# A change to a kernel

A Trainium2 kernel in raw Bass. Each change is traced through the code before it is run; then its result is given, and at the end why.

## The inputs

From the reference program:

~~~python
kernel_name = 'mk_gnn_resnorm_d4_gnn_r8_44db38'
~~~

The reference program's inputs, by name, type and shape:

~~~text
x: float32 [6250, 128]
src: int32 [100000]
dst: int32 [100000]
edge_attr_128: float32 [100000, 128]
edge_type_3: int32 [100000]
edge_weight: float32 [100000]
L0_gnn_u: float32 [64, 128]
L0_gnn_W0: float32 [128, 384]
L0_gnn_b0: float32 [128]
L0_gnn_W1: float32 [128, 128]
L0_gnn_b1: float32 [128]
L0_gnn_W2: float32 [128, 128]
L0_gnn_b2: float32 [128]
L0_gnn_g0: float32 [128]
L0_gnn_bt0: float32 [128]
L0_gnn_g1: float32 [128]
L0_gnn_bt1: float32 [128]
L0_gnn_g2: float32 [128]
L0_gnn_bt2: float32 [128]
L1_gnn_W: float32 [128, 128]
L1_gnn_b: float32 [128]
L2_gnn_Wmsg: float32 [3, 256, 128]
L2_gnn_bmsg: float32 [3, 128]
L2_gnn_Wupd: float32 [256, 128]
L2_gnn_bupd: float32 [128]
L2_gnn_gamma: float32 [128]
L2_gnn_beta: float32 [128]
L3_gnn_W: float32 [128, 128]
L3_gnn_b: float32 [128]
L3_gnn_gamma: float32 [128]
L3_gnn_beta: float32 [128]
~~~

## The kernel

This version passes the check below. Parts that the changes do not touch are left out, as marked.

~~~python
from contextlib import ExitStack
import concourse.bass as bass
from concourse import mybir
ALU = mybir.AluOpType
ACT = mybir.ActivationFunctionType
AX_X = mybir.AxisListType.X
F32 = mybir.dt.float32
BF16 = mybir.dt.bfloat16
I32 = mybir.dt.int32
U32 = mybir.dt.uint32
DVE = mybir.EngineType.DVE
PE = mybir.EngineType.PE
SP = mybir.EngineType.SP
P = 128
N = 6250
E = 100000
D = 128
TYPES = 3
GROUPS = -(-N // P)
# ... lines 20 to 24 left out
CB = 7
ARING = 4
COLS = 784
BATCHES = COLS // CB
ROUNDS = BATCHES // ARING
FULL = E // P
TAIL = E - FULL * P
LEFT = FULL % CB
# ... lines 33 to 38 stand in the diff
BLK_SHIFT = 2
MAXB = (E + (BLK - 1) * GROUPS * GROUPS) // BLK
NBLK = MAXB + P
ZSPAN = 2048
TILES = 258
RING = 6
RR = TILES // RING
# ... lines 46 to 51 stand in the diff
LANE_SETS = RING // 2
PAY = 8
P_ONE, P_TYPE, P_W, P_DST, P_SRC, P_TO = 0, 1, 4, 5, 6, 7
ONE = D
ROW_A = D + PAY
ROW_G = D + 6
AW = D + 5
# ... lines 59 to 61 left out
assert LASTB * LASTP == GROUPS * (GROUPS + 1)
# ... lines 63 to 72 left out
def first_of(i):
    return isinstance(i, int) and i == 0
class Chain:
    def __init__(self, eng, sem):
        self.eng, self.sem, self.n, self.at = eng, sem, 0, None
    def mark(self, ins):
        self.n += 1
        ins.then_inc(self.sem, 1)
        return self.n if self.at is None else self.at + (self.n - self.start)
    def last(self):
        return self.n if self.at is None else self.at + (self.n - self.start)
    def wait(self, value):
        self.eng.wait_ge(self.sem, value)
    def link(self, ins):
        self.wait(self.mark(ins))
    def enter(self, i, per):
        self.start, self.per, self.at = self.n, per, i * per + self.n
    def leave(self, turns):
        assert self.n - self.start == self.per, (self.n - self.start, self.per)
        self.n = self.start + self.per * turns
        self.at = None
def gnn_kernel(nc, x, src, dst, edge_attr, edge_type, edge_weight, u, W0, b0, W1, b1, W2, b2,
               g0, bt0, g1, bt1, g2, bt2, L1W, L1b, Wmsg, bmsg, Wupd, bupd, gam2, bet2,
               W3, b3, gam3, bet3, out):
    with ExitStack() as ctx:
        def sb(name, shape, dt=F32):
            return ctx.enter_context(nc.sbuf_tensor(name, shape, dt))
        def sem(name):
            return ctx.enter_context(nc.semaphore(name))
# ... lines 102 to 106 left out
        key_rows = dram("key_rows", [COLS, P], I16)
        src_rows = dram("src_rows", [COLS, P], BF16)
        last_blocks = dram("last_blocks", [GROUPS, GROUPS + 1], U32)
        X = sb("X", [P, GROUPS, D])
# ... lines 111 to 124 left out
        def listed(k, dt=F32):
            v = B[:, k * COLS:(k + 1) * COLS]
# ... lines 127 to 130 left out
        sg = listed(7).bitcast(BF16).rearrange("p (k c) -> p k c", k=2)
        assert 8 * COLS <= GROUPS * D
        def work(at, n):
            assert at + n <= GROUPS * AW
            return sums_flat[:, at:at + n], at + n
        hot1_f, at = work(0, 2 * GROUPS * HB)
# ... lines 137 to 146 stand in the diff
        junk = junk_f.bitcast(BF16).rearrange("p (j n) -> p j n", j=CB)
        src_bc_f, at = work(at, ARING * CB * P // 2)
        src_bc = src_bc_f.bitcast(BF16).rearrange("p (s n) -> p s n", s=ARING)
        key_t = work(4242, CB * P // 2)[0][0:KROWS].bitcast(I16).rearrange("p (q n) -> p q n", q=CB)
        src_t = work(4242 + CB * P // 2, CB * P // 2)[0][0:KROWS].bitcast(BF16).rearrange("p (q n) -> p q n", q=CB)
        pay8 = pays_raw[:, 0:COLS * PAY].rearrange("p (c w) -> p c w", w=PAY)
# ... lines 153 to 162 left out
        ident = sb("ident", [P, P])
        ident_h = sb("ident_h", [P, P], BF16)
        before = sb("before", [P, P])
        ones = sb("ones", [P, P])
        eps_col = sb("eps_col", [P, 1])
        group_f = pays_raw[:, COLS * PAY:COLS * PAY + 2 * GROUPS * HB].rearrange("p (k g c) -> p k g c", k=2, g=GROUPS)
        assert COLS * PAY + 2 * GROUPS * HB <= TILES * BLK * PAY
        group_e = sb("group_e", [P, 2, GROUPS, HB], BF16)
# ... lines 171 to 179 left out
        base_rows = tables[0:GROUPS, 5 * GROUPS:6 * GROUPS]
        pair_sums = tables[0:PAIR, 6 * GROUPS:8 * GROUPS]
        first_b = sb("first_b", [GROUPS, 2, GROUPS])
# ... lines 183 to 186 left out
        key_bc = pays_raw[:, COLS * PAY:COLS * PAY + ARING * CB * P // 2].bitcast(I16).rearrange(
            "p (s n) -> p s n", s=ARING)
        rank = sb("rank", [P, 2, CB])
        found = sb("found", [P, 2, CB, 2])
        idx_edges = sb("idx_edges", [P, ARING, CB], U32)
        blk_i = sb("blk_i", [P, CB], I32)
        tile_on = B[0:GROUPS, 0:2 * TILES].rearrange("p (k t) -> p k t", k=2)
        tile_f = B[0:1, COLS:COLS + 2 * TILES].rearrange("p (k t) -> p k t", k=2)
# ... lines 195 to 199 left out
        local0 = B[:, 2 * COLS:2 * COLS + TILES]
        away = B[:, 3 * COLS:3 * COLS + 2 * TILES].rearrange("p (k t) -> p k t", k=2)
# ... lines 202 to 227 left out
        ps = ctx.enter_context(nc.psum_tensor("ps", [P, 8, 512], F32))
        lanes_turned = ps[0:LCOLS, 6:8, :].rearrange("p b n -> p (b n)").bitcast(BF16)[:, 0:LTURNS * P].rearrange(
# ... lines 230 to 234 left out
        def bank(b, n=512):
            return ps[:, b, 0:n]
        def banks(b, n):
            return ps[:, b:b + 2, :].rearrange("p b n -> p (b n)")[:, 0:n]
        keys_in, lists_in, x_in, w_in = (sem(s) for s in ("keys_in", "lists_in", "x_in", "w_in"))
        pad_ready, consts, const_chain, lists_chain = (sem(s) for s in (
            "pad_ready", "consts", "const_chain", "lists_chain"))
        zero_done, last_ready, last_out, last_zero = (sem(s) for s in (
            "zero_done", "last_ready", "last_out", "last_zero"))
        chain_sem = sem("vector_chain")
        hot1_ready, hot1_used = sem("hot1_ready"), sem("hot1_used")
        tables_made, tables_turned = sem("tables_made"), sem("tables_turned")
        pays_ready = sem("pays_ready")
        keys_ready, keys_t, src_t_out, rows_made, rows_out = (sem(s) for s in (
# ... lines 249 to 256 stand in the diff
        tile_ready, tile_done, at_ready = sem("tile_ready"), sem("tile_done"), sem("at_ready")
        lanes_chain, lanes_ready = sem("lanes_chain"), sem("lanes_ready")
        rows_in = [sem(f"rows_in{r}") for r in range(RING)]
        kept, hot_ready, products, added = sem("kept"), sem("hot_ready"), sem("products"), sem("added")
        cols_ready, shown, src_hots, gathered, staged = (sem(s) for s in (
            "cols_ready", "shown", "src_hots", "gathered", "staged"))
        sent = [sem(f"sent{r}") for r in range(RING)]
        turned_lanes, lane_rows_made, lane_rows_out = (sem(s) for s in (
            "turned_lanes", "lane_rows_made", "lane_rows_out"))
        prep_in, prep_t, prep_out, bc_done, bc_copied, bias0_done, bias0_out = (sem(s) for s in (
            "prep_in", "prep_t", "prep_out", "bc_done", "bc_copied", "bias0_done", "bias0_out"))
        st = {s: {k: sem(f"{s}_{k}") for k in ks} for s, ks in
              (("mlp0", "ztcmr"), ("mlp1", "mr"), ("mlp2", "mr"), ("x1", "ztr"), ("f1", "ztcmr"), ("g2", "ztcmr"),
               ("h2", "ztcmr"), ("f2", "ztcmr"), ("g3", "zr"), ("f3", "ztcmr"), ("x3", "ztr"))}
        bn_in = sem("bn_in")
        mv_done, sd_done = sem("mv_done"), sem("sd_done")
        bnsd_in, bnsd_out = sem("bnsd_in"), sem("bnsd_out")
        x1_ready, y_ready, y_out = (sem(s) for s in ("x1_ready", "y_ready", "y_out"))
        bn_applied, stats_done, x_normed, sums_zero, sums_zero2 = (sem(s) for s in (
            "bn_applied", "stats_done", "x_normed", "sums_zero", "sums_zero2"))
        xt_done, xt_copied = sem("xt_done"), sem("xt_copied")
        norm_ready, gelu_done, f1_scaled = sem("norm_ready"), sem("gelu_done"), sem("f1_scaled")
        b_normed = sem("b_normed")
        f2_scaled, scaled_b = sem("f2_scaled"), sem("scaled_b")
        deg_ready, deg_sd = sem("deg_ready"), sem("deg_sd")
        loops_ready, y_ready2 = sem("loops_ready"), sem("y_ready2")
        y_scaled, z_scaled = sem("y_scaled"), sem("z_scaled")
        block = ctx.enter_context(nc.Block())
        def tslot(j, base=0):
            return ps[:, base + j // 4, (j % 4) * D:(j % 4 + 1) * D]
# ... lines 287 to 294 left out
            return v.rearrange("(a d) -> a d", a=1)
        def by_group(v):
            return (v[0:(GROUPS - 1) * P, :].rearrange("(g p) d -> p g d", p=P),
                    v[(GROUPS - 1) * P:N, :])
        def main_edges(a):
            return a[0:P * FULL].rearrange("(p c) -> p c", c=FULL)
# ... lines 301 to 306 stand in the diff
            return ps[0:KROWS, 3 + k, 0:CB * P // 2].bitcast(BF16).rearrange("p (q n) -> p q n", q=CB)
        def tile_cols(table, k, i, n=RING):
            return table[0:1, k, bass.ds(i * RING, n)] if k is not None else table[0:1, bass.ds(i * RING, n)]
        def loaded(table, k, i, engine, top):
            return nc.values_load_multi_w_load_instructions(
                tile_cols(table, k, i), engines=[engine], min_val=0, max_val=top,
                skip_runtime_bounds_check_because="the tables hold addresses within their tensors")[1]
        @block.sync
        def _(sp):
# ... lines 316 to 335 left out
            def load_keys(r, a):
                for to, v, n in ((key_bc, key_rows, P), (src_bc, src_rows, P // 2)):
                    sp.dma_start(to[0:n, a, :], v[bass.ds(r * CB, CB), :].rearrange("c n -> (c n)")[None, :].broadcast_to(
# ... lines 339 to 362 left out
            def next_keys(r, a):
                if not first_of(r):
                    sp.wait_ge(ranked, r)
                    sp.sem_inc(issued, 1)
                load_keys(r + (ARING - 1), (a + ARING - 1) % ARING)
            def refill(i, a, n=CB, keys=True):
                sp.wait_ge(scattered[a], i * (16 * CB))
                sp.sem_inc(issued, 1)
# ... lines 371 to 385 left out
            def load_tiles(q):
                table, rows, k = (slots, slot_rows, 0) if q == 0 else (gbuf, node_rows, 1)
                with sp.Fori(0, RR) as i:
                    at = loaded(at_blk, k, i, SP, MAXB)
                    for r in range(RING):
# ... lines 391 to 393 left out
                        sp.dma_start(rows[:, r, :], table[bass.ds(at[r], P), :]).then_inc(rows_in[r], 16)
# ... lines 395 to 397 left out
            for layer in range(1, 4):
                if layer == 2:
                    sp.wait_ge(lane_rows_out, 16)
                    sp.wait_ge(st["f1"]["m"], STEPS)
                    with sp.Fori(0, RR) as i:
                        for r in range(RING):
                            sp.wait_ge(src_hots, i * RING + (TILES - RING + r + 1))
                            sp.sem_inc(issued, 1)
                            sp.dma_start(lane_bc[r // LANE_SETS][:, r % LANE_SETS, :],
                                         lane_rows[bass.ds(i * (RING * BLK) + r * BLK, BLK), :].rearrange(
                                             "c n -> (c n)")[None, :].broadcast_to([P, BLK * P])).then_inc(rows_in[r], 16)
# ... lines 409 to 423 left out
        def _(pool):
# ... lines 425 to 450 left out
            pool.tensor_copy(ident_h[:, :], ident[:, :]).then_inc(consts, 1)
# ... lines 452 to 454 left out
            for t in range(TYPES):
                pool.tensor_scalar(pay8[:, :, P_TYPE + t], type_i, float(t), None, ALU.is_equal).then_inc(pays_ready, 1)
# ... lines 457 to 460 left out
            pool.sem_inc(issued, 1)
            pool.wait_ge(last_out, 32)
            pool.sem_inc(issued, 1)
# ... lines 464 to 468 left out
            pool.sem_inc(issued, 1)
            edges = slots.rearrange("b (k w) -> (b k) w", k=BLK)
            def scatter_edges(i, u, arrived, lanes=(P,) * CB):
                pool.wait_ge(staged_a, i * ARING + (u + 1))
                pool.sem_inc(issued, 1)
                pool.wait_ge(placed, i * ARING + (u + 1))
                pool.sem_inc(issued, 1)
                pool.wait_ge(edge_in[u], arrived)
                pool.sem_inc(issued, 1)
# ... lines 478 to 491 left out
            steps.mark(pool.tensor_tensor(local0[:, :], key_s[:, :, 0, P_SRC], back[:, 0, :], ALU.add))
            lane_f = dst_key[:, :].rearrange("p (t k) -> p t k", k=BLK)
            steps.link(pool.tensor_tensor(lane_f, key_s[:, :, :, P_SRC],
                                          back[:, 0, :, None].broadcast_to([P, TILES, BLK]), ALU.add))
            pool.tensor_copy(lanes[:, :], dst_key[:, :]).then_inc(lanes_ready, 1)
            steps.mark(pool.tensor_scalar(away[:, 0, :], local0[:, :], 0.5, NOWHERE, ALU.is_lt, ALU.mult))
            steps.link(pool.tensor_scalar(away[:, 1, :], local0[:, :], P + 0.5, NOWHERE, ALU.is_gt, ALU.mult))
# ... lines 499 to 501 left out
            for t, by in ((0, -P), (2, P)):
                part = big[:, 2 * GROUPS * D - TILES * BLK:2 * GROUPS * D].rearrange("p (t k) -> p t k", k=BLK)
                steps.link(pool.tensor_scalar(part, key_s[:, :, :, P_TYPE + t], float(by), None, ALU.mult))
# ... lines 505 to 507 left out
            def scatter_blocks(layer):
                with pool.Fori(0, RR) as i:
                    for r in range(RING):
                        pool.wait_ge(staged, i * RING + ((layer - 1) * TILES + 3 + r + 1))
                        pool.sem_inc(issued, 1)
# ... lines 513 to 519 left out
            for i in range(STEPS):
                t = Bt[:, i * STEP:(i + 1) * STEP, :]
                pool.wait_ge(b_normed, (i + 1) * STEP)
                pool.tensor_tensor(t, t, bc[:, 0:1, :].broadcast_to([P, STEP, D]), ALU.mult).then_inc(scaled_b, 1)
                pool.wait_ge(scaled_b, i + 1)
                pool.tensor_tensor(t, t, bc[:, 1:2, :].broadcast_to([P, STEP, D]), ALU.add).then_inc(
                    norm_ready, 1)
            pool.wait_ge(st["f2"]["z"], GROUPS)
            pool.memset(sums_flat, 0.0).then_inc(sums_zero2, 1)
            scatter_blocks(3)
        W_LOADS = 1 + 3 + 2 * TYPES + 1 + 1 + 13 + VECTORS
        @block.scalar
        def _(act):
            act.sem_inc(staged, 3)
# ... lines 534 to 542 stand in the diff
            def turn_nodes(i, js):
                for j in js:
                    g = i * STEP + j
                    act.copy(zr[:, j, :], X[:, bass.ds(g, 1), :].rearrange("p a d -> p (a d)")).then_inc(
                        prep_in, 1)
                    act.wait_ge(xt_done, g + 1)
                    act.copy(A[:, bass.ds(g * D, D)], bank(7, D)).then_inc(xt_copied, 1)
            act.wait_ge(keys_t, 2)
            act.copy(src_t, turned_keys(0)).then_inc(src_t_out, 1)
# ... lines 552 to 556 left out
            for k in range(6):
                act.wait_ge(prep_t, k + 1)
                act.copy(wT[:, k, :], bank(7, D)).then_inc(prep_out, 1)
            for k in range(2):
                act.wait_ge(bc_done, k + 1)
                n = min(4, VECTORS - 4 * k)
                act.copy(bc[:, 4 * k:4 * k + n, :].rearrange("p k d -> p (k d)"), bank(7, n * D)).then_inc(
                    bc_copied, 1)
            act.wait_ge(bias0_done, 1)
            act.activation(bias0[:, :], ps[:, 7, 0:1], ACT.Identity, bias=cols[:, 1:2]).then_inc(bias0_out, 1)
# ... lines 567 to 574 left out
            def keep(q):
                with act.Fori(0, RR) as i:
                    for r in range(RING):
                        act.wait_ge(rows_in[r], i * 16 + (16 * RR * q + 16))
                        if q == 0:
                            act.copy(pays[:, bass.ds(i * RING + r, 1), :].rearrange("p a (k w) -> p (a k) w", k=BLK),
                                     slot_rows[:, r, :].rearrange("p (k w) -> p k w", k=BLK)[:, :, D:ROW_A]).then_inc(
                                kept, 1)
                        else:
                            act.copy(dst_key[:, bass.ds(i * (RING * BLK) + r * BLK, BLK)],
                                     node_rows[:, r, :].rearrange("p (k w) -> p k w", k=BLK)[:, :, AW]).then_inc(kept, 1)
            def send(layer):
                base = (layer - 1) * TILES
                def send_tiles(i):
                    for r in range(RING):
                        act.wait_ge(gathered, i * RING + (RING + base + r + 1))
                        if layer > 1 or not first_of(i):
                            act.wait_ge(sent[r], i * 16 + 16 * RR * (layer - 1))
                        act.copy(idx_blk[:, r:r + 1], to_blk[:, bass.ds(i * RING + r, 1)])
                        rows = node_rows[:, r, :].rearrange("p (k w) -> p k w", k=BLK)
                        parts = bank(3 + r % 3).rearrange("p (k d) -> p k d", k=BLK)
                        at = i * RING + r
# ... lines 597 to 606 left out
                if layer == 1:
                    act.wait_ge(turned_lanes, 1)
                    act.copy(lane_turn, lanes_turned).then_inc(lane_rows_made, 1)
# ... lines 610 to 613 left out
            def copy_t(stage, i):
                act.wait_ge(st[stage]["t"], i + 1)
                act.copy(zt_flat, tslots()).then_inc(st[stage]["c"], 1)
# ... lines 617 to 663 left out
            def g2_copy(i):
# ... lines 665 to 667 left out
                act.copy(zt2[:, :, :].rearrange("p j d -> p (j d)"), tslots(4)).then_inc(st["g2"]["c"], 1)
# ... lines 669 to 702 left out
            def own_t(i, count=2):
# ... lines 704 to 706 left out
                act.copy(zt_flat[:, 0:count * D], bank(4, count * D)).then_inc(st["h2"]["c"], 1)
# ... lines 708 to 768 left out
        def _(pe):
            pe.sem_inc(products, RING)
            pe.sem_inc(gathered, RING)
            def count_buckets(b, s):
                pe.wait_ge(hot1_ready, b + 1)
                left, right = (hot1[:, s, k].rearrange("p g c -> p (g c)") for k in range(2))
                for j in range(HB // 2):
                    ins = pe.matmul(ps[0:PAIR, 0, 0:PAIR], left[:, j::HB // 2], right[:, j::HB // 2],
                                    start=first_of(b) and j == 0, stop=True, skip_group_check=True)
# ... lines 778 to 786 left out
            with pe.Fori(1, COLS // HB // 2) as i:
                for s in range(2):
                    count_buckets(i * 2 + s, s)
            pe.wait_ge(tables_made, 1)
            for c in range(2):
                ins = pe.matmul(ps[0:GROUPS, 7, 256:256 + GROUPS], ident[0:PAIR, c:PAIR:2], pair_sums[:, c:PAIR:2],
                                start=c == 0, stop=c == 1)
            ins.then_inc(tables_turned, 1)
            pe.wait_ge(tables_made, 2)
            pe.transpose(ps[0:GROUPS, 7, 0:GROUPS], blocks_f[:, 0, :], ident[0:GROUPS, 0:GROUPS]).then_inc(tables_turned, 1)
            pe.wait_ge(tables_made, 3)
            pe.matmul(ps[0:GROUPS, 7, 64:68], before[0:GROUPS, 0:GROUPS], heads[:, 0:4], start=True,
# ... lines 799 to 824 stand in the diff
                for u in range(ARING):
                    look_up_batch(i, u)
            pe.wait_ge(w_in, 16 * W_LOADS)
            for k in range(6):
                if k:
                    pe.wait_ge(prep_out, k)
                pe.transpose(bank(7, D), wraw[:, k, :], ident[:, :]).then_inc(prep_t, 1)
# ... lines 832 to 839 left out
            pe.matmul(ps[:, 7, 0:1], wT[:, 2, :], cols[:, 0:1], start=True, stop=True).then_inc(bias0_done, 1)
            pe.wait_ge(bias0_out, 1)
            with pe.Fori(2, 2 + STEPS) as i:
                for u in range(ARING):
                    look_up_batch(i, u)
                    for j in range(2 * u, min(2 * u + 2, STEP)):
                        pe.wait_ge(prep_in, (i - 2) * STEP + (j + 1))
                        pe.transpose(bank(7, D), zr[:, j, :], ident[:, :]).then_inc(xt_done, 1)
            with pe.Fori(2 + STEPS, ROUNDS) as i:
                for u in range(ARING):
# ... lines 850 to 856 stand in the diff
                pe.matmul(bank(b + 1, TILES), heads[:, 8 + k:9 + k].broadcast_to([GROUPS, P]), tile_on[:, k, :],
                          start=True, stop=True)
                pe.matmul(bank(b + 2, TILES), ones[0:GROUPS, :], tile_on[:, k, :],
                          start=True, stop=True).then_inc(tile_done, 1)
            def reduce(q):
                width = ONE + 1 if q == 0 else AW if q == 1 else D
# ... lines 863 to 882 left out
            def gather(layer):
                base = (layer - 1) * TILES
                nodes = X[:, :, :].rearrange("p g d -> p (g d)") if layer == 1 else A
                def show_lanes(i, r):
                    h, k = r // (RING // 2), r % (RING // 2)
                    pe.wait_ge(cols_ready, i * 2 + ((layer // 2) * HALVES + h + 1))
                    for j in range(BLK):
                        ins = pe.matmul(bank(r % 3)[:, j * P:(j + 1) * P],
                                        lane_cols[:, h, k * BLK + j:k * BLK + j + 1].broadcast_to([P, P]),
                                        ident_h[:, :], start=True, stop=True)
                    ins.then_inc(shown, 1)
                def gather_tiles(i, ahead=RING):
                    at = loaded(at_msg if layer == 2 else at_x, None, i, PE, (GROUPS - 1) * D * (TYPES if layer == 2 else 1))
                    for r in range(RING):
                        pe.wait_ge(src_hots, i * RING + (base + r + 1))
                        pe.wait_ge(staged, i * RING + (base + r + 1))
                        for j in range(BLK):
                            to = bank(3 + r % 3)[:, j * P:(j + 1) * P]
                            if layer == 2:
                                for t in range(TYPES):
                                    ins = pe.matmul(to, hots3[:, r % 2, t, j * P:(j + 1) * P],
                                                    msgs_flat[:, bass.ds(at[r] + t * D, D)],
# ... lines 905 to 1051 left out
        def _(dve):
            chain = Chain(dve, chain_sem)
            mark, link, wait = chain.mark, chain.link, chain.wait
            def tile(v, g):
                return v[:, bass.ds(g, 1), :].rearrange("p a d -> p (a d)")
            dve.sem_inc(added, 3)
            dve.memset(src_i[:, FULL:COLS], NO_NODE)
            dve.memset(dst_i[:, FULL:COLS], NO_NODE)
            dve.memset(type_i[:, FULL:COLS], 0)
            dve.memset(w_f[:, FULL:COLS], 0.0)
            dve.memset(X[:, GROUPS - 1, :], 0.0).then_inc(pad_ready, 1)
            dve.wait_ge(keys_in, 64)
            mark(dve.tensor_scalar(tmp_i, src_i, SHIFT, None, ALU.arith_shift_right))
            link(dve.tensor_scalar(tmp2_i, dst_i, SHIFT, None, ALU.arith_shift_right))
            mark(dve.tensor_scalar(sg[:, 0, :], tmp_i, 64.0, None, ALU.mult))
            link(dve.tensor_copy(sg[:, 1, :], tmp2_i))
            link(dve.tensor_tensor(key_f, sg[:, 0, :], sg[:, 1, :], ALU.add))
            dve.sem_inc(keys_ready, 1)
            dve.wait_ge(consts, 12)
            def hot_pairs(b, s):
                dve.tensor_tensor(hot1[:, s], sg[:, :, None, bass.ds(b * HB, HB)].broadcast_to([P, 2, GROUPS, HB]),
# ... lines 1073 to 1077 left out
            with dve.Fori(1, COLS // HB // 2) as i:
# ... lines 1079 to 1081 left out
            dve.wait_ge(hot1_used, COLS // HB)
            dve.tensor_copy(pair_sums, ps[0:PAIR, 0, 0:PAIR]).then_inc(tables_made, 1)
            dve.wait_ge(tables_turned, 1)
            def ceil_shift(to, to_i, of, up, shift):
                link(dve.tensor_scalar(to, of, float(up), None, ALU.add))
                link(dve.tensor_copy(to_i, to))
                link(dve.tensor_scalar(to_i, to_i, shift, None, ALU.arith_shift_right))
                return dve.tensor_copy(to, to_i)
            ins = ceil_shift(blocks_f[:, 0, :], small_i[0:GROUPS, :], ps[0:GROUPS, 7, 256:256 + GROUPS], BLK - 1, BLK_SHIFT)
            ins.then_inc(tables_made, 1)
            dve.wait_ge(tables_made, 2)
            mark(dve.tensor_tensor_scan(upto[:, 0, :], blocks_f[:, 0, :], blocks_f[:, 0, :], 0.0, ALU.add, ALU.bypass))
            dve.wait_ge(tables_turned, 2)
            link(dve.tensor_copy(blocks_f[:, 1, :], ps[0:GROUPS, 7, 0:GROUPS]))
            link(dve.tensor_tensor_scan(upto[:, 1, :], blocks_f[:, 1, :], blocks_f[:, 1, :], 0.0, ALU.add, ALU.bypass))
            mark(dve.tensor_copy(heads[:, 0:2], upto[:, :, GROUPS - 1]))
            link(ceil_shift(heads[:, 2:4], heads_i[:, :], upto[:, :, GROUPS - 1], P - 1, SHIFT))
            dve.sem_inc(tables_made, 1)
            dve.wait_ge(tables_turned, 3)
            link(dve.tensor_copy(heads[:, 4:8], ps[0:GROUPS, 7, 64:68]))
            for k in (1, 0):
                link(dve.scalar_tensor_tensor(out=first_b[:, k, :], in0=upto[:, k, :], scalar=heads[:, 4 + k:5 + k],
# ... lines 1104 to 1111 stand in the diff
            link(dve.scalar_tensor_tensor(out=last_b[:, 0:GROUPS], in0=first_b[:, 0, :], scalar=-1.0,
# ... lines 1113 to 1123 stand in the diff
                                  group_e[:, :, :, 0:CB], ALU.is_equal).then_inc(hot2_ready, 1)
                dve.wait_ge(key_in[u], i * 32 + 32)
                dve.tensor_scalar(src_hot[:, s, :], src_bc[0:GROUPS, u, :], row64[0:GROUPS, :], None, ALU.is_equal).then_inc(
                    src_ready, 1)
                if not (first_of(i) and u == 0):
                    dve.wait_ge(ranked, r)
                for j in range(CB):
                    ins = dve.scalar_tensor_tensor(out=junk[:, j, :], in0=key_bc[:, u, j * P:(j + 1) * P], scalar=key_f[:, bass.ds(r * CB + j, 1)],
# ... lines 1132 to 1137 stand in the diff
                dve.tensor_tensor(prod[:, :, :, :],
                                  looked_up(s)[:, :, 0:2 * GROUPS].rearrange("p j (k g) -> p j k g", k=2),
# ... lines 1140 to 1155 stand in the diff
                for u in range(ARING):
                    if u < ahead:
                        show(i + (u + 1) // ARING, (u + 1) % ARING)
                    place(i, u)
            show(0, 0)
            place_round(0)
# ... lines 1162 to 1164 left out
            for k in range(2):
                mark(dve.tensor_tensor(heads[:, 10 + k:11 + k], heads[:, 6 + k:7 + k], heads[:, 2 + k:3 + k], ALU.add))
                mark(dve.scalar_tensor_tensor(out=heads[:, 8 + k:9 + k], in0=heads[:, 6 + k:7 + k], scalar=-float(P),
                                              in1=heads[:, 4 + k:5 + k], op0=ALU.mult, op1=ALU.add))
                mark(dve.tensor_scalar(tile_on[:, k, :], tile_ids[:, :], heads[:, 6 + k:7 + k], None, ALU.is_ge))
            link(dve.tensor_scalar(tile_f[:, 0, :], tile_ids[0:1, :], float(P), -float(MAXB), ALU.mult, ALU.add))
            for k in range(2):
# ... lines 1172 to 1178 stand in the diff
                mark(dve.tensor_copy(back[:, k, :], bank(b, TILES)))
                link(dve.tensor_tensor(tile_f[:, 1, :], tile_f[:, 0, :], ps[0:1, b + 2, 0:TILES], ALU.mult))
                link(dve.scalar_tensor_tensor(out=at_blk[:, k, :], in0=tile_f[:, 1, :], scalar=float(MAXB),
                                              in1=ps[0:1, b + 1, 0:TILES], op0=ALU.add, op1=ALU.add))
                mark(dve.tensor_scalar(at_sum[:, k, :], back[0:1, k, :], -AW / P, None, ALU.mult))
                if k == 0:
                    mark(dve.tensor_scalar(at_x[:, :], back[0:1, 0, :], -1.0, None, ALU.mult))
                    mark(dve.tensor_scalar(at_msg[:, :], back[0:1, 0, :], -float(TYPES), None, ALU.mult))
            wait(chain.last())
            dve.sem_inc(at_ready, 1)
            def own_terms(i, first, count=2):
                dve.wait_ge(st["h2"]["m"], i + 1)
                groups = [(5 + k, first + k) for k in range(count)]
                for t in range(TYPES):
                    for b, g in groups:
                        part = ps[:, b, t * D:(t + 1) * D]
                        share = ctype[:, t, bass.ds(g, 1)]
                        if t == 0:
                            ins = dve.tensor_scalar(tile(At, g), part, share, None, ALU.mult)
                        else:
                            ins = dve.scalar_tensor_tensor(out=tile(At, g), in0=part, scalar=share,
                                                           in1=tile(At, g), op0=ALU.mult, op1=ALU.add)
                        if t < TYPES - 1:
                            mark(ins)
                    if t < TYPES - 1:
                        for b, g in groups if t == 0 else ():
                            dve.tensor_tensor(tile(Bt, g), ps[:, b, TYPES * D:], bc[:, 2 + TYPES, :], ALU.add)
                        wait(chain.last())
                ins.then_inc(st["h2"]["r"], 1)
            def reduce(q, sums_from=None):
                width = ONE + 1 if q == 0 else AW if q == 1 else D
                k = 0 if q == 0 else 1
                def one_hot(i, r):
                    dve.wait_ge(products, i * RING + (q * TILES + r + 1))
                    at = i * RING + r
# ... lines 1214 to 1217 left out
                    else:
                        key = dst_key[:, bass.ds(at * BLK, BLK)][:, :, None]
                    dve.scalar_tensor_tensor(out=hots[:, r, :].rearrange("p (k d) -> p k d", k=BLK),
                                             in0=key.broadcast_to([P, BLK, P]), scalar=back[:, k, bass.ds(at, 1)],
                                             in1=lane_ids[:, None, :].broadcast_to([P, BLK, P]),
                                             op0=ALU.add, op1=ALU.is_equal).then_inc(hot_ready, 1)
                def tiles(i, ahead=RING, beside=None):
                    at = loaded(at_sum, k, i, DVE, (GROUPS - 1) * AW)
                    for r in range(RING):
                        dve.wait_ge(products, i * RING + (q * TILES + RING + r + 1))
                        dve.wait_ge(added, i * RING + (q * TILES + r + 3))
                        to = sums_flat[:, bass.ds(at[r], width)]
                        dve.tensor_tensor(to, to, bank(r % 3, width), ALU.add).then_inc(added, 1)
# ... lines 1231 to 1288 left out
            def variances(i=None):
# ... lines 1290 to 1299 left out
                dve.scalar_tensor_tensor(out=mv[:, 1, part], in0=mv[:, 1, part], scalar=1.0 / D,
                                         in1=sd[:, part], op0=ALU.mult, op1=ALU.add).then_inc(mv_done, 1)
# ... lines 1302 to 1318 left out
            def edge_means(i):
                for j in range(STEP):
                    g = i * STEP + j
                    dve.tensor_scalar(zr[:, j, :], tile(sums, g)[:, 0:D], rcnt[:, bass.ds(g, 1)], None,
                                      ALU.mult).then_inc(st["mlp0"]["z"], 1)
# ... lines 1324 to 1345 left out
            for k, stage in enumerate(("mlp0", "mlp1")):
                c, ins = batch_norm(k, stage)
                link(ins)
                dve.tensor_scalar(A[:, :], A[:, :], c[:, 2:3], c[:, 3:4], ALU.mult, ALU.add).then_inc(
# ... lines 1350 to 1372 left out
            dve.sem_inc(deg_ready, 1)
            for t in range(TYPES):
                mark(dve.tensor_tensor(ctype[:, t, :], sums[:, :, D + 1 + t], rcnt[:, :], ALU.mult))
            def f1_operands(i):
                if not first_of(i):
                    dve.wait_ge(st["f1"]["t"], i)
                for j in range(STEP):
                    g = i * STEP + j
                    dve.scalar_tensor_tensor(out=zr[:, j, :], in0=tile(sums, g)[:, 0:D],
                                             scalar=rcnt[:, bass.ds(g, 1)], in1=tile(X, g),
                                             op0=ALU.mult, op1=ALU.add).then_inc(st["f1"]["z"], 1)
# ... lines 1384 to 1404 left out
            def f1_scales(i):
                scales(i)
                dve.sem_inc(f1_scaled, 1)
            dve.sem_inc(st["g2"]["r"], NEAR)
# ... lines 1409 to 1435 left out
            def f2_operands(i):
                if not first_of(i):
                    dve.wait_ge(st["f2"]["t"], i)
                for j in range(STEP):
                    g = i * STEP + j
                    dve.scalar_tensor_tensor(out=zr[:, j, :], in0=tile(sums, g)[:, 0:D],
                                             scalar=rcnt[:, bass.ds(g, 1)], in1=tile(At, g),
                                             op0=ALU.mult, op1=ALU.add).then_inc(st["f2"]["z"], 1)
            def f2_results(i, operands=None):
# ... lines 1445 to 1453 left out
                dve.sem_inc(f2_scaled, 1)
# ... lines 1455 to 1475 left out
            dve.sem_inc(z_scaled, 1)
# ... lines 1477 to 1484 left out
            def f3_operands(i):
                for j in range(STEP):
                    g = i * STEP + j
                    dve.scalar_tensor_tensor(out=zr[:, j, :], in0=tile(sums, g)[:, 0:D],
                                             scalar=dinv[:, bass.ds(g, 1)], in1=tile(At, g),
                                             op0=ALU.mult, op1=ALU.add).then_inc(st["f3"]["z"], 1)
# ... lines 1491 to 1504 left out
            dve.sem_inc(y_scaled, 1)
# ... lines 1506 to 1529 left out
~~~

## The check

Each version is built for the chip and then run in the instruction-level simulator with its race detector on. The run must end, and the outputs must be finite and agree with the reference within bounds. A version can fail by a data race, a semaphore race, a deadlock, NaN or inf, wrong values, a read of memory that it has not written, or a refusal by the build. The simulator fills memory that was never written with NaN and refuses most reads of bytes that still belong to an earlier tile.

## Change 1, to the kernel above

~~~diff
--- before.py
+++ after.py
@@ -33,6 +33,7 @@
 assert ROUNDS * ARING * CB == COLS and COLS - CB < FULL < FULL + 1 <= COLS
 HB = 14
 KROWS = COLS // CB
+F16 = mybir.dt.float16
 I16 = mybir.dt.int16
 PAIR = 2 * GROUPS
 BLK = 4
@@ -46,6 +47,8 @@
 assert (MAXB + GROUPS * (P - 1)) // P <= TILES and RR * RING == TILES
 assert NBLK - ZSPAN <= E // BLK
 HALVES = 2 * RR
+CENTRE = MAXB * BLK // 2
+assert CENTRE < 65504 - 32 and CB * P < 2048
 LCOLS = 86
 LTURNS = TILES * BLK // LCOLS
 assert LCOLS * LTURNS == TILES * BLK
@@ -137,10 +140,14 @@
         hot1 = hot1_f.bitcast(BF16).rearrange("p (s k g c) -> p s k g c", s=2, k=2, g=GROUPS)
         hot2_f, at = work(0, 2 * GROUPS * CB)
         hot2 = hot2_f.bitcast(BF16).rearrange("p (s k g c) -> p s k g c", s=2, k=2, g=GROUPS)
-        src_hot_f, at = work(2 * GROUPS * HB, 2 * CB * P)
-        src_hot = src_hot_f[0:GROUPS].rearrange("p (s n) -> p s n", s=2)
-        run_f, at = work(at, 4 * 2 * GROUPS)
-        running = run_f[0:GROUPS].rearrange("p (s w) -> p s w", s=4)
+        src_hot_f, at = work(2 * GROUPS * HB, CB * P)
+        src_hot = src_hot_f[0:GROUPS].bitcast(F16).rearrange("p (s n) -> p s n", s=2)
+        next_f, at = work(at, GROUPS)
+        next_rows = next_f[0:GROUPS]
+        bases_f, at = work(at, 2 * 2 * GROUPS)
+        bases = bases_f[0:GROUPS].bitcast(F16).rearrange("p (s k w) -> p s k w", s=2, k=2)
+        counts_f, at = work(at, CB * GROUPS)
+        counts = counts_f[0:GROUPS].bitcast(F16).rearrange("p (s n) -> p s n", s=2)
         prod_f, at = work(at, CB * 2 * GROUPS)
         prod = prod_f.rearrange("p (j k g) -> p j k g", j=CB, k=2)
         junk_f, at = work(at, CB * P // 2)
@@ -249,8 +256,8 @@
             "keys_ready", "keys_t", "src_t_out", "rows_made", "rows_out"))
         hot2_ready, src_ready, ranked = (sem(s) for s in ("hot2_ready", "src_ready", "ranked"))
         key_in = [sem(f"key_in{r}") for r in range(ARING)]
-        snap, hist, looked, look_used, summed, pos_done, blk_done, placed = (sem(s) for s in (
-            "snap", "hist", "looked", "look_used", "summed", "pos_done", "blk_done", "placed"))
+        counted, counts_taken, bases_steps, bases_ready, looked, look_used, place_steps, placed = (sem(s) for s in (
+            "counted", "counts_taken", "bases_steps", "bases_ready", "looked", "look_used", "place_steps", "placed"))
         edge_in = [sem(f"edge_in{r}") for r in range(ARING)]
         scattered = [sem(f"scattered{r}") for r in range(ARING)]
         staged_a, issued = sem("staged_a"), sem("issued")
@@ -301,6 +308,8 @@
         def last_edges(a):
             return a[P * FULL:E].rearrange("(p c) -> p c", c=1)
         attr_main = edge_attr[0:P * FULL, :].rearrange("(p c) d -> p c d", c=FULL)
+        def counts_of(s):
+            return ps[0:GROUPS, 5 + s, 0:CB * GROUPS]
         def looked_up(s):
             return banks(1 + 2 * s, CB * P).rearrange("p (j n) -> p j n", n=P)
         def turned_keys(k):
@@ -534,9 +543,10 @@
             act.sem_inc(kept, RING)
             def place_batch(i, u):
                 r = i * ARING + u
-                for j in range(CB):
-                    act.wait_ge(hist, r * CB + (j + 1))
-                    act.copy(running[:, (u * CB + j + 1) % 4, 0:GROUPS], ps[0:GROUPS, 0, 0:GROUPS]).then_inc(snap, 1)
+                act.wait_ge(counted, r + 1)
+                if not (first_of(i) and u < 2):
+                    act.wait_ge(looked, r - 1)
+                act.copy(counts[:, u % 2, :], counts_of(u % 2)).then_inc(counts_taken, 1)
                 if not first_of(i):
                     act.wait_ge(scattered[u], i * (16 * CB))
                 act.copy(edge_rows[:, u, :, D:D + P_TO], pay8[:, bass.ds(r * CB, CB), 0:P_TO]).then_inc(staged_a, 1)
@@ -799,26 +809,38 @@
                       stop=True).then_inc(tables_turned, 1)
             pe.wait_ge(tables_made, 4)
             pe.transpose(ps[0:GROUPS, 7, 128:128 + GROUPS], first_b[:, 1, :], ident[0:GROUPS, 0:GROUPS]).then_inc(tables_turned, 1)
-            pe.wait_ge(tables_made, 5)
-            pe.matmul(ps[0:GROUPS, 0, 0:GROUPS], ident[0:GROUPS, 0:GROUPS], base_rows, start=True, stop=True)
-            def look_up(i, u, j):
+            def count_batch(i, u):
                 r, s = i * ARING + u, u % 2
-                c = r * CB + j
-                pe.wait_ge(snap, c + 1)
-                pe.matmul(ps[0:GROUPS, 0, 0:GROUPS], hot2[:, s, 0, :, j], hot2[:, s, 1, :, j], start=False,
-                          stop=True, skip_group_check=True).then_inc(hist, 1)
-                ins = pe.matmul(looked_up(s)[:, j, 0:2 * GROUPS], src_hot[:, s, j * P:(j + 1) * P],
-                                running[:, (u * CB + j) % 4, :], start=True, stop=True)
+                for j in range(CB):
+                    ins = pe.matmul(counts_of(s)[:, j * GROUPS:].rearrange("p (n g) -> p n g", g=GROUPS),
+                                    hot2[:, s, 0, :, j],
+                                    hot2[:, s, 1, :, j][:, None, :].broadcast_to([P, CB - j, GROUPS]),
+                                    start=j == 0, stop=j == CB - 1, skip_group_check=True)
+                ins.then_inc(counted, 1)
+            def look_up(u, j):
+                s = u % 2
+                to, hot = looked_up(s)[:, j, 0:2 * GROUPS], src_hot[:, s, j * P:(j + 1) * P]
+                pe.matmul(to, hot, bases[:, s, 0, :], start=True, stop=False, skip_group_check=True)
+                ins = pe.matmul(to, hot, bases[:, s, 1, :], start=False, stop=j == 0, skip_group_check=True)
+                if j:
+                    ins = pe.matmul(to[:, 0:GROUPS], hot, counts[:, s, (j - 1) * GROUPS:j * GROUPS], start=False,
+                                    stop=True, skip_group_check=True)
                 if j == CB - 1:
                     ins.then_inc(looked, 1)
             def look_up_batch(i, u):
                 r, s = i * ARING + u, u % 2
                 pe.wait_ge(hot2_ready, r + 1)
+                if not (first_of(i) and u < 2):
+                    pe.wait_ge(counts_taken, r - 1)
+                    pe.wait_ge(bases_ready, r)
+                count_batch(i, u)
                 pe.wait_ge(src_ready, r + 1)
                 if not (first_of(i) and u < 2):
                     pe.wait_ge(look_used, r - 1)
+                pe.wait_ge(bases_ready, r + 1)
+                pe.wait_ge(counts_taken, r + 1)
                 for j in range(CB):
-                    look_up(i, u, j)
+                    look_up(u, j)
             pe.wait_ge(src_t_out, 1)
             pe.wait_ge(rows_made, 1)
             for i in range(2):
@@ -850,7 +872,9 @@
                     look_up_batch(i, u)
             pe.wait_ge(tile_ready, 1)
             pe.wait_ge(xt_copied, GROUPS)
-            pe.wait_ge(snap, COLS + 1)
+            pe.wait_ge(bases_ready, BATCHES + 1)
+            pe.wait_ge(counts_taken, BATCHES)
+            pe.wait_ge(look_used, BATCHES)
             for k, b in ((0, 5), (1, 1)):
                 pe.matmul(bank(b, TILES), row128[0:GROUPS, 0:1].broadcast_to([GROUPS, P]), tile_on[:, k, :],
                           start=True, stop=True)
@@ -1104,8 +1128,9 @@
                                               in1=blocks_f[:, k, :], op0=ALU.add, op1=ALU.subtract))
                 if k:
                     dve.sem_inc(tables_made, 1)
-            dve.tensor_scalar(base_rows, first_b[:, 0, :], float(BLK), None, ALU.mult).then_inc(tables_made, 1)
-            mark(dve.tensor_scalar(running[:, 0, 0:GROUPS], first_b[:, 0, :], float(BLK), None, ALU.mult))
+            link(dve.tensor_scalar(next_rows, first_b[:, 0, :], float(BLK), -float(CENTRE), ALU.mult, ALU.add))
+            link(dve.tensor_copy(bases[:, 0, 0, 0:GROUPS], next_rows))
+            mark(dve.tensor_tensor(bases[:, 0, 1, 0:GROUPS], next_rows, bases[:, 0, 0, 0:GROUPS], ALU.subtract))
             mark(dve.tensor_scalar(last_b[:, GROUPS:GROUPS + 1], heads[:, 0:1], 0.0, NOWHERE, ALU.mult, ALU.add))
             link(dve.tensor_scalar(blocks_f[:, 2, :], blocks_f[:, 0, :], 0.0, NOWHERE, ALU.is_equal, ALU.mult))
             link(dve.tensor_tensor(blocks_f[:, 2, :], blocks_f[:, 2, :], blocks_f[:, 0, :], ALU.add))
@@ -1113,11 +1138,13 @@
                                           in1=blocks_f[:, 2, :], op0=ALU.add, op1=ALU.add))
             dve.sem_inc(last_ready, 1)
             dve.wait_ge(tables_turned, 4)
-            for k in range(4):
-                mark(dve.tensor_tensor(running[:, k, GROUPS:2 * GROUPS], ps[0:GROUPS, 7, 128:128 + GROUPS],
-                                       first_b[:, 0, :], ALU.subtract))
+            link(dve.tensor_tensor(base_rows, ps[0:GROUPS, 7, 128:128 + GROUPS], first_b[:, 0, :], ALU.subtract))
+            for s in range(2):
+                link(dve.tensor_copy(bases[:, s, 0, GROUPS:2 * GROUPS], base_rows))
+                mark(dve.tensor_tensor(bases[:, s, 1, GROUPS:2 * GROUPS], base_rows, bases[:, s, 0, GROUPS:2 * GROUPS],
+                                       ALU.subtract))
             wait(chain.last())
-            dve.sem_inc(snap, 1)
+            dve.sem_inc(bases_ready, 1)
             def show(i, u):
                 r, s = i * ARING + u, u % 2
                 dve.tensor_tensor(hot2[:, s], sg[:, :, None, bass.ds(r * CB, CB)].broadcast_to([P, 2, GROUPS, CB]),
@@ -1132,6 +1159,19 @@
                                                    in1=before[:, :], op0=ALU.is_equal, op1=ALU.mult,
                                                    accum_out=rank[:, s, j:j + 1])
                 ins.then_inc(ranked, 1)
+                next_bases(i, u)
+            def next_bases(i, u):
+                r, s = i * ARING + u, u % 2
+                to = bases[:, 1 - s, :, 0:GROUPS]
+                dve.wait_ge(counted, r + 1)
+                dve.wait_ge(bases_ready, r + 1)
+                dve.tensor_tensor(next_rows, next_rows, counts_of(s)[:, (CB - 1) * GROUPS:], ALU.add).then_inc(bases_steps, 1)
+                dve.wait_ge(bases_steps, r * 2 + 1)
+                if not (first_of(i) and u == 0):
+                    dve.wait_ge(looked, r)
+                dve.tensor_copy(to[:, 0, :], next_rows).then_inc(bases_steps, 1)
+                dve.wait_ge(bases_steps, r * 2 + 2)
+                dve.tensor_tensor(to[:, 1, :], next_rows, to[:, 0, :], ALU.subtract).then_inc(bases_ready, 1)
             def place(i, u):
                 r, s = i * ARING + u, u % 2
                 dve.wait_ge(looked, r + 1)
@@ -1140,16 +1180,17 @@
                                   hot2[:, s, 1].rearrange("p g j -> p j g")[:, :, None, :].broadcast_to(
                                       [P, CB, 2, GROUPS]), ALU.mult).then_inc(look_used, 1)
                 dve.wait_ge(look_used, r + 1)
-                dve.tensor_reduce(found[:, s], prod[:, :, :, :], AX_X, ALU.add).then_inc(summed, 1)
-                dve.wait_ge(summed, r + 1)
+                dve.tensor_reduce(found[:, s], prod[:, :, :, :], AX_X, ALU.add).then_inc(place_steps, 1)
+                dve.wait_ge(place_steps, r * 3 + 1)
                 dve.wait_ge(ranked, r + 1)
                 if not first_of(i):
                     dve.wait_ge(scattered[u], i * (16 * CB))
-                dve.tensor_tensor(idx_edges[:, u, :], found[:, s, :, 0], rank[:, s, :], ALU.add).then_inc(pos_done, 1)
-                dve.wait_ge(pos_done, r + 1)
+                dve.scalar_tensor_tensor(out=idx_edges[:, u, :], in0=found[:, s, :, 0], scalar=float(CENTRE),
+                                         in1=rank[:, s, :], op0=ALU.add, op1=ALU.add).then_inc(place_steps, 1)
+                dve.wait_ge(place_steps, r * 3 + 2)
                 dve.tensor_scalar(blk_i[:, :], idx_edges[:, u, :].bitcast(I32), BLK_SHIFT, None,
-                                  ALU.arith_shift_right).then_inc(blk_done, 1)
-                dve.wait_ge(blk_done, r + 1)
+                                  ALU.arith_shift_right).then_inc(place_steps, 1)
+                dve.wait_ge(place_steps, r * 3 + 3)
                 dve.tensor_tensor(edge_rows[:, u, :, D + P_TO], found[:, s, :, 1], blk_i[:, :], ALU.add).then_inc(
                     placed, 1)
             def place_round(i, ahead=ARING):
@@ -1172,7 +1213,7 @@
                 link(dve.scalar_tensor_tensor(out=tile_on[:, k, :], in0=tile_ids[:, :], scalar=heads[:, 10 + k:11 + k],
                                               in1=tile_on[:, k, :], op0=ALU.is_lt, op1=ALU.mult))
             dve.sem_inc(tile_ready, 1)
-            dve.wait_ge(snap, COLS + 1)
+            dve.wait_ge(looked, BATCHES)
             link(dve.memset(sums_flat, 0.0))
             for k, b in ((0, 5), (1, 1)):
                 dve.wait_ge(tile_done, k + 1)
~~~

### Trace

1. Hunks in order.
 - `F16`, `CENTRE` and an assert are added.
 - The `sums_flat` layout changes: `src_hot` becomes fp16, and `next_rows`, `bases` and `counts` replace `running`.
 - Semaphores: `snap, hist, summed, pos_done, blk_done` leave. `counted, counts_taken, bases_steps, bases_ready, place_steps` arrive, so 8 names replace 8.
 - `counts_of(s)` is PSUM bank 5+s.
 - ACT: one copy per batch instead of seven.
 - PE: `count_batch`, and a three-matmul `look_up` on banks 1-2 or 3-4. The tile-stage waits change.
 - DVE: new setup of `bases`, new `next_bases`, new `place` counts, and the index gets `CENTRE` added. The wait before the memset changes.

2. Constants. GROUPS=49, CB=7, BATCHES=112, MAXB=107203//4=26800, CENTRE=53600. The assert holds (53600<65472, 896<2048).
 - Words in `sums_flat`: src_hot 1372..2268, next_rows ..2317, bases ..2513, counts ..2856, prod ..3542, junk ..3990, src_bc ..5782, limit 6517.
 - Views: 896 words are 1792 fp16 = 2x896. 196 words are 392 = 2x2x98. 343 words are 686 = 2x343. All divide, and an fp16 start at an odd half-word is element-aligned.

3. Does the fixed 4242 of `key_t` and `src_t` now hurt? They cover 4242..4690 and 4690..5138.
 - Before the change `src_bc` began at 4690, so src_t lay on its slot 0 and key_t lay on junk.
 - Now src_bc slot 0 is 3990..4438 and slot 1 is 4438..4886, so key_t lies under slots 0 and 1, and src_t under slots 1 and 2.
 - The loads into src_bc read `src_rows`, and those into key_bc read `key_rows`. Their rows must have left key_t and src_t first. `load_keys` issues both for each slot, and the stores have the shared semaphore `rows_out`. The wait on it is in a left-out line. A key_bc load of slot 0 precedes the src_bc load of slot 0, so both row tables have to be complete for the passing version too. The printed lines show no fault here.

4. Are the counts right? At j=0 the matmul covers n=7 blocks of 49 with `start`, 343 columns of one 2 KiB bank. At j=3 it adds to blocks 3..6, and at j=6 to block 6 only. Block m therefore holds the sum of columns 0..m.
 - `look_up` j adds block j-1, the exclusive prefix. Block 6 advances `next_rows`. This matches the old running table.
 - Output partitions 0..48 and bf16 operands are legal.

5. Does `start=True` at each j in `looked_up` wipe a neighbour? The Trainium skill's PSUM page says first_mm clears bits of the bank, not data. j=0 has finished its two matmuls before j=1 starts, and matmuls complete in program order. Within one j, hi overwrites, lo accumulates, and the count accumulates on 0:49. No group stays open across a later start.

6. Precision. `next_rows` runs from -53600 to about 53600. The fp16 step there is 32, so hi leaves an integer remainder of at most 16, exact in lo. Counts reach at most 896, exact in fp16. Base differences lie within 26800 and split likewise. The sum in PSUM is fp32. `found + CENTRE + rank` is an exact integer below 2^24.
 - Padded edges: their one-hots are zero, so idx becomes 53600+rank instead of rank. If scattered, they would already have overwritten low rows in the passing version; the `lanes` argument exists for the short batch. Its call is left out.

7. Setup. `link` on next_rows, then on the hi copy, and `mark` on lo. `link` on base_rows follows `tables_turned` 4, then hi and lo for s=0 and 1. `wait(chain.last())` comes before `sem_inc(bases_ready,1)`. bases[1] lacks only its 0:49 columns, and `next_bases(0)` fills them. The old `tables_made` 5 has no printed waiter left.

8. First trips.
 - Batch 0: PE waits hot2_ready 1 and counts into bank 5, counted=1. ACT copies, counts_taken=1. Look-up needs src_ready 1, bases_ready 1 and counts_taken 1, and gives looked=1. DVE `next_bases(0)` waits counted 1 and bases_ready 1, writes bases[1], bases_steps 1 and 2, bases_ready=2.
 - Batch 1: PE needs bases_ready 2. DVE waits looked 1 before its hi copy into bases[0], which look-up 0 read.
 - Batch 2: PE waits counts_taken 1 and bases_ready 2 before refilling bank 5. Those are exactly ACT's and DVE's reads of batch 0. ACT waits looked 1 before rewriting counts[0].

9. Deadlock? DVE at `next_bases(r)` needs count r, which sits behind look-up r-1. That needs look_used r-2 (place r-3, earlier on DVE), bases_ready r (`next_bases(r-2)`, done) and counts_taken r (ACT batch r-1). At r=50: look_used 48, bases_ready 50, counts_taken 50; all are available without `next_bases(50)`. ACT batch r-1 may wait behind the scatter of batch r-6, whose `place` is long done.
 - ACT interleaves `turn_nodes`. The old look-up already needed six of ACT's seven copies of the same batch before the transposes, so ACT must copy first. No new cycle.

10. Buffer reuse in `show(r)`: hot2[s] and src_hot[s] were read by count and look-up r-2. `place(r-2)` waited looked r-1 before this. prod's read of hot2 is covered by look_used.

11. Do ACT and DVE read one bank at once? `act.copy(counts[...], counts_of(u % 2))` and the DVE add over `counts_of(s)[:, (CB - 1) * GROUPS:]` both wait for counted r+1. Nothing orders them, and both touch bank 5+s, partitions 0..48. The PSUM page says even ScalarE-read against VectorE-read collides on hardware.
 - Both are reads, so no bytes conflict. On timing, hot2_ready comes before src_hot and seven rank instructions on DVE, while PE needs only seven short matmuls. ACT's copy of 343 columns should usually finish before DVE arrives. This stays open as a possible bank conflict, depending on whether the detector treats two unordered reads as one.

12. Last trips. r=111 gives bases_ready 113 = BATCHES+1, counts_taken 112, look_used 112. PE waits for all three before writing banks 5-7 and 1-3. DVE waits looked 112 before the memset; that implies ACT's writes and PE's reads of sums_flat are over. The last bases write precedes `place(111)`, whose own waits follow it on DVE. place_steps runs r*3+1..3, three increments per batch, 336 at the end.

13. Operands: tensor_tensor takes one PSUM input, fp16 writes go to SBUF only, and both matmul operands are 16-bit. Legal.

14. Weighing: values, counts and reuse all close. The riskiest new access is the bank 5/6 refill, closed by `pe.wait_ge(counts_taken, r - 1)` and `pe.wait_ge(bases_ready, r)`. The residual risk is the unordered pair of reads in step 11. The forecast is a pass, with a race report on that bank as the main alternative.

Verdict before the run: it passes the check (chance of passing: 70 in 100).

### Result

The version failed with a data race.

~~~text
PsumBankConflict: PSUM bank conflict (core 0): DVE READ(ps) and the earlier Activation READ(ps) both use PSUM bank 5, partitions 0-31, and nothing orders them: the earlier instruction is Activation instruction #2 and engine DVE is only synchronized with Activation instructions through #1.
Prior Instruction I-1257 : ACT TensorCopy wait:S[counted]>=1 out=[dt.float16@big_set+30114:[[38122, 49], [1, 343]]] in=[dt.float32@ps_set+2560:[[4096, 49], [1, 343]]]  update:S[counts_taken]++1
Current Instruction I-6183 : DVE TensorTensor wait:S[bases_ready]>=1 out=[dt.float32@big_set+14812:[[19061, 49], [1, 49]]] in=[dt.float32@big_set+14812:[[19061, 49], [1, 49]], dt.float32@ps_set+2854:[[4096, 49], [1, 49]]] op=AluOpType.add  update:S[bases_steps]++1
~~~

## Trying a fix

Step 11 found it: the message's Activation READ is the 343-column `counts` copy, its DVE READ the 49-column add in `next_bases`, both on bank 5. DVE has to wait for `counts_taken` at `r + 1` before the add, which serves bank 6 too.

~~~diff
--- before.py
+++ after.py
@@ -1165,4 +1165,5 @@
                 to = bases[:, 1 - s, :, 0:GROUPS]
                 dve.wait_ge(counted, r + 1)
+                dve.wait_ge(counts_taken, r + 1)
                 dve.wait_ge(bases_ready, r + 1)
                 dve.tensor_tensor(next_rows, next_rows, counts_of(s)[:, (CB - 1) * GROUPS:], ALU.add).then_inc(bases_steps, 1)
~~~

`counts_taken` rises when ACT's copy of batch r completes, so DVE's read follows it in either bank; PE's refill already waits for both readers. The new risk is a cycle: that copy needs `looked` r-1 and ACT's batch r-1, whose slot wait needs only the scatter of batch r-5, placed long before `next_bases(r)`. None appears in printed lines. Left-out ACT lines, or a fault the stop hid, remain possible; a pass is expected. Chance of passing: 87 in 100.

The patched version passed the check.

The run confirms that ordering DVE's read after ACT's clears the report; nothing was run on a chip. The patch cures the fault and serves both banks, since both use one line. The two reads can no longer overlap, and DVE now also waits for the ACT work ahead of each copy. The kept `dve.wait_ge(counted, r + 1)` adds no order, as `counts_taken` implies it.

## Why change 1 failed

By the Trainium skill's PSUM page, two engines may not use one bank and quadrant at once, reads included, whatever the columns. Before the change only ACT read bank 0 while it held the running table; DVE's read of that bank for `pair_sums` comes earlier, in the setup. A chip can be harmed too: the page measured ScalarE-read with VectorE-read as `PSUM_COLLISION`, mostly with wrong data. Whether these two reads overlap in time on a chip is not run.

The trace in hindsight. Step 11 found the exact pair, said "Nothing orders them" and cited the page's rule for two reads. It then weakened this with "Both are reads, so no bytes conflict" and "ACT's copy of 343 columns should usually finish before DVE arrives". Expected timing is not an order, and the check counts a missing order. DVE's `dve.wait_ge(counted, r + 1)` beside ACT's `act.wait_ge(counted, r + 1)` already decided the case. Step 14 ranked it as a residual risk and forecast a pass, naming the bank refill as riskiest although its two waits close it.

Steps 2, 8 and 12 hold.

To carry over. When a change gives one PSUM bank and quadrant a second reader on another engine, look for a semaphore wait, or a chain of waits, that orders one reader after the other. If both are released by the same producer's increment and nothing else orders them, count it as a bank conflict whatever the columns or the expected timing.
